# Placement of the cross-attention phase's on-chip buffers relative to the query phase's staging buffers

A Trainium2 kernel in raw Bass, reviewed for correctness before it was run.

## The reference

~~~python
import numpy as np
import jax
import jax.numpy as jnp
def _softmax(x, axis=-1):
    return jax.nn.softmax(x, axis=axis)
def _gelu(x):
    return jax.nn.gelu(x, approximate=True)
def _silu(x):
    return jax.nn.silu(x)
def _sigmoid(x):
    return jax.nn.sigmoid(x)
def _layernorm(x, axis=-1, eps=1e-05):
    m = jnp.mean(x, axis=axis, keepdims=True)
    v = jnp.var(x, axis=axis, keepdims=True)
    return (x - m) / jnp.sqrt(v + eps)
def _scatter_add(tgt, idx, src, axis=0):
    return tgt.at[idx].add(src)
def _segment_sum(src, seg, n):
    return jax.ops.segment_sum(src, seg, n)
kernel_name = 'mk_decoder_preln_d1_seqx_r8_a9c4f9'
def setup_inputs(seed: int=0):
    np.random.seed(seed)
    _w = jnp.asarray
    def _rec_inputs():
        import jax
        import jax.numpy as jnp
        _rk = jax.random.key(seed)
        x = -0.0002928 + 1 * jax.random.normal(jax.random.fold_in(_rk, 1), (32, 100, 256), jnp.float32)
        _lenS = 100 - jax.random.randint(jax.random.fold_in(_rk, 7), (32,), 0, max(1, 100 // 4) + 1, jnp.int32)
        _lenS2 = 1444 - jax.random.randint(jax.random.fold_in(_rk, 8), (32,), 0, max(1, 1444 // 4) + 1, jnp.int32)
        _ctx_512P = jax.random.normal(jax.random.fold_in(_rk, 11), (32, 16, 64), jnp.float32)
        _ctx_512c = jax.random.dirichlet(jax.random.fold_in(_rk, 511), 0.3 * jnp.ones((16,), jnp.float32), (32, 1444))
        _ctx_512t = jnp.einsum('bsk,bkd->bsd', _ctx_512c, _ctx_512P)
        _ctx_512t = _ctx_512t * jax.lax.rsqrt(jnp.mean(jnp.square(_ctx_512t)) + 1e-12) * 0.953939
        ctx_512 = 0.000227908 + 0.99994 * (_ctx_512t + 0.3 * jax.random.normal(jax.random.fold_in(_rk, 611), (32, 1444, 64), jnp.float32))
        return (x, ctx_512)
    x, ctx_512 = _rec_inputs()
    def _L0_attn_setup():
        import jax, jax.numpy as jnp
        import numpy as np
        B, S, E, H = (2, 256, 256, 16)
        HD = E // H
        EPS = 1e-05
        def _retention(x, Wq, bq, Wk, bk, Wv, bv, Wg, bg, Wo, bo, gn_w, gn_b, decay):
            b, s, e = x.shape
            h = decay.shape[0]
            hd = e // h
            scaling = hd ** (-0.5)
            def heads(t):
                return t.reshape(b, s, h, hd).transpose(0, 2, 1, 3)
            q = heads((x @ Wq + bq) * scaling)
            k = heads(x @ Wk + bk)
            v = heads(x @ Wv + bv)
            idx = jnp.arange(s)
            diff = idx[:, None] - idx[None, :]
            causal = diff >= 0
            diff_c = jnp.where(causal, diff, 0).astype(jnp.float32)
            D = jnp.where(causal[None], jnp.exp(decay[:, None, None] * diff_c[None]), 0.0)
            ret = jnp.einsum('bhid,bhjd->bhij', q, k) * D[None]
            scale = jnp.clip(jnp.abs(jax.lax.stop_gradient(ret).sum(-1, keepdims=True)), 1.0, None)
            ret = ret / scale
            attn = jnp.einsum('bhij,bhjd->bhid', ret, v)
            attn = attn.transpose(0, 2, 1, 3).reshape(b, s, e)
            g = attn.reshape(b, s, h, hd)
            mu = g.mean(-1, keepdims=True)
            var = g.var(-1, keepdims=True)
            g = (g - mu) / jnp.sqrt(var + EPS)
            g = g.reshape(b, s, e) * gn_w + gn_b
            gate = jax.nn.silu(x @ Wg + bg)
            return gate * g @ Wo + bo
        key = jax.random.key(seed)
        ks = jax.random.split(key, 12)
        std = 0.02
        def lin(k, din, dout):
            kw, kb = jax.random.split(k)
            W = jax.random.normal(kw, (din, dout), jnp.float32) * std
            b = jnp.zeros((dout,), jnp.float32)
            return (W, b)
        x = jax.random.normal(ks[0], (B, S, E), jnp.float32)
        Wq, bq = lin(ks[1], E, E)
        Wk, bk = lin(ks[2], E, E)
        Wv, bv = lin(ks[3], E, E)
        Wg, bg = lin(ks[4], E, E)
        Wo, bo = lin(ks[5], E, E)
        gn_w = jnp.ones((E,), jnp.float32)
        gn_b = jnp.zeros((E,), jnp.float32)
        decay = jnp.log(1.0 - 2.0 ** (-5.0 - jnp.arange(H, dtype=jnp.float32)))
        return dict(x=x, Wq=Wq, bq=bq, Wk=Wk, bk=bk, Wv=Wv, bv=bv, Wg=Wg, bg=bg, Wo=Wo, bo=bo, gn_w=gn_w, gn_b=gn_b, decay=decay)
    _L0_attn_all = _L0_attn_setup()
    _L0_attn_in = {k: v for k, v in _L0_attn_all.items() if k in ('Wq', 'bq', 'Wk', 'bk', 'Wv', 'bv', 'Wg', 'bg', 'Wo', 'bo', 'gn_w', 'gn_b', 'decay')}
    del _L0_attn_all
    def _L0_xattn_setup():
        import jax, jax.numpy as jnp
        import numpy as np
        B, S, L = (2, 128, 128)
        DIM_Q, H, K, D_C, D_CQ, R = (256, 16, 128, 64, 192, 64)
        def _rope_tables(length, dim):
            inv = 1.0 / 10000.0 ** (jnp.arange(0, dim, 2, dtype=jnp.float32) / dim)
            f = jnp.arange(length, dtype=jnp.float32)[:, None] * inv[None, :]
            sin = jnp.repeat(jnp.sin(f), 2, axis=-1)
            cos = jnp.repeat(jnp.cos(f), 2, axis=-1)
            return (sin, cos)
        def _rotate_half(x):
            half = x.shape[-1] // 2
            return jnp.concatenate([-x[..., half:], x[..., :half]], axis=-1)
        def _apply_rope(x, sin, cos):
            return x * cos + _rotate_half(x) * sin
        key = jax.random.key(seed)
        ks = jax.random.split(key, 8)
        return {'hidden_q': jax.random.normal(ks[0], (B, S, DIM_Q), jnp.float32), 'kv_c': jax.random.normal(ks[1], (B, L, D_C), jnp.float32), 'Wq': jax.random.normal(ks[2], (H * K, DIM_Q), jnp.float32) / np.sqrt(DIM_Q).astype(np.float32), 'w_kc_q': jax.random.normal(ks[3], (H, K, D_CQ), jnp.float32) / np.sqrt(K).astype(np.float32), 'w_kc_kv': jax.random.normal(ks[4], (H, K, D_C), jnp.float32) / np.sqrt(K).astype(np.float32), 'W_qr': jax.random.normal(ks[5], (H, D_CQ, R), jnp.float32) / np.float32(np.sqrt(D_CQ) * np.sqrt(R)), 'W_kr': jax.random.normal(ks[6], (H, D_C, R), jnp.float32) / np.sqrt(D_C).astype(np.float32), 'Wo': jax.random.normal(ks[7], (DIM_Q, H * K), jnp.float32) / np.sqrt(H * K).astype(np.float32)}
    _L0_xattn_all = _L0_xattn_setup()
    _L0_xattn_in = {k: v for k, v in _L0_xattn_all.items() if k in ('Wq', 'w_kc_q', 'w_kc_kv', 'W_qr', 'W_kr', 'Wo')}
    del _L0_xattn_all
    def _L0_ffn_setup():
        import jax, jax.numpy as jnp
        import numpy as np
        EPS = 1e-08
        def _quantize(w):
            gamma = jnp.mean(jnp.abs(w))
            return jnp.clip(jnp.round(w / (gamma + EPS)), -1.0, 1.0)
        def _bitlinear(x, w):
            return jnp.matmul(x, _quantize(w).T)
        key = jax.random.key(seed)
        k1, k2, k3, k4 = jax.random.split(key, 4)
        d, h = (256, 704)
        x = jax.random.normal(k1, (4, 256, d), dtype=jnp.float32)
        w1 = jax.random.normal(k2, (h, d), dtype=jnp.float32)
        w2 = jax.random.normal(k3, (h, d), dtype=jnp.float32)
        w3 = jax.random.normal(k4, (d, h), dtype=jnp.float32)
        return {'x': x, 'w1': w1, 'w2': w2, 'w3': w3}
    _L0_ffn_all = _L0_ffn_setup()
    _L0_ffn_in = {k: v for k, v in _L0_ffn_all.items() if k in ('w1', 'w2', 'w3')}
    del _L0_ffn_all
    return {'x': x, 'ctx_512': ctx_512, 'L0_attn_Wq': _L0_attn_in['Wq'], 'L0_attn_bq': _L0_attn_in['bq'], 'L0_attn_Wk': _L0_attn_in['Wk'], 'L0_attn_bk': _L0_attn_in['bk'], 'L0_attn_Wv': _L0_attn_in['Wv'], 'L0_attn_bv': _L0_attn_in['bv'], 'L0_attn_Wg': _L0_attn_in['Wg'], 'L0_attn_bg': _L0_attn_in['bg'], 'L0_attn_Wo': _L0_attn_in['Wo'], 'L0_attn_bo': _L0_attn_in['bo'], 'L0_attn_gn_w': _L0_attn_in['gn_w'], 'L0_attn_gn_b': _L0_attn_in['gn_b'], 'L0_attn_decay': _L0_attn_in['decay'], 'L0_xattn_Wq': _L0_xattn_in['Wq'], 'L0_xattn_w_kc_q': _L0_xattn_in['w_kc_q'], 'L0_xattn_w_kc_kv': _L0_xattn_in['w_kc_kv'], 'L0_xattn_W_qr': _L0_xattn_in['W_qr'], 'L0_xattn_W_kr': _L0_xattn_in['W_kr'], 'L0_xattn_Wo': _L0_xattn_in['Wo'], 'L0_ffn_w1': _L0_ffn_in['w1'], 'L0_ffn_w2': _L0_ffn_in['w2'], 'L0_ffn_w3': _L0_ffn_in['w3']}
def reference(x, ctx_512, L0_attn_Wq, L0_attn_bq, L0_attn_Wk, L0_attn_bk, L0_attn_Wv, L0_attn_bv, L0_attn_Wg, L0_attn_bg, L0_attn_Wo, L0_attn_bo, L0_attn_gn_w, L0_attn_gn_b, L0_attn_decay, L0_xattn_Wq, L0_xattn_w_kc_q, L0_xattn_w_kc_kv, L0_xattn_W_qr, L0_xattn_W_kr, L0_xattn_Wo, L0_ffn_w1, L0_ffn_w2, L0_ffn_w3):
    import jax
    import jax.numpy as jnp
    def _L0_attn_ref(x, Wq, bq, Wk, bk, Wv, bv, Wg, bg, Wo, bo, gn_w, gn_b, decay):
        import jax, jax.numpy as jnp
        import numpy as np
        B, S, E, H = (2, 256, 256, 16)
        HD = E // H
        EPS = 1e-05
        def _retention(x, Wq, bq, Wk, bk, Wv, bv, Wg, bg, Wo, bo, gn_w, gn_b, decay):
            b, s, e = x.shape
            h = decay.shape[0]
            hd = e // h
            scaling = hd ** (-0.5)
            def heads(t):
                return t.reshape(b, s, h, hd).transpose(0, 2, 1, 3)
            q = heads((x @ Wq + bq) * scaling)
            k = heads(x @ Wk + bk)
            v = heads(x @ Wv + bv)
            idx = jnp.arange(s)
            diff = idx[:, None] - idx[None, :]
            causal = diff >= 0
            diff_c = jnp.where(causal, diff, 0).astype(jnp.float32)
            D = jnp.where(causal[None], jnp.exp(decay[:, None, None] * diff_c[None]), 0.0)
            ret = jnp.einsum('bhid,bhjd->bhij', q, k) * D[None]
            scale = jnp.clip(jnp.abs(jax.lax.stop_gradient(ret).sum(-1, keepdims=True)), 1.0, None)
            ret = ret / scale
            attn = jnp.einsum('bhij,bhjd->bhid', ret, v)
            attn = attn.transpose(0, 2, 1, 3).reshape(b, s, e)
            g = attn.reshape(b, s, h, hd)
            mu = g.mean(-1, keepdims=True)
            var = g.var(-1, keepdims=True)
            g = (g - mu) / jnp.sqrt(var + EPS)
            g = g.reshape(b, s, e) * gn_w + gn_b
            gate = jax.nn.silu(x @ Wg + bg)
            return gate * g @ Wo + bo
        return _retention(x, Wq, bq, Wk, bk, Wv, bv, Wg, bg, Wo, bo, gn_w, gn_b, decay)
    def _L0_xattn_ref(hidden_q, kv_c, Wq, w_kc_q, w_kc_kv, W_qr, W_kr, Wo):
        import jax, jax.numpy as jnp
        import numpy as np
        B, S, L = (2, 128, 128)
        DIM_Q, H, K, D_C, D_CQ, R = (256, 16, 128, 64, 192, 64)
        def _rope_tables(length, dim):
            inv = 1.0 / 10000.0 ** (jnp.arange(0, dim, 2, dtype=jnp.float32) / dim)
            f = jnp.arange(length, dtype=jnp.float32)[:, None] * inv[None, :]
            sin = jnp.repeat(jnp.sin(f), 2, axis=-1)
            cos = jnp.repeat(jnp.cos(f), 2, axis=-1)
            return (sin, cos)
        def _rotate_half(x):
            half = x.shape[-1] // 2
            return jnp.concatenate([-x[..., half:], x[..., :half]], axis=-1)
        def _apply_rope(x, sin, cos):
            return x * cos + _rotate_half(x) * sin
        Bv, Sv, _ = hidden_q.shape
        _, Lv, _ = kv_c.shape
        q_hk = (hidden_q @ Wq.T).reshape(Bv, Sv, H, K)
        q_big = jnp.einsum('bshk,hkq->bshq', q_hk, w_kc_q)
        sin_q, cos_q = _rope_tables(Sv, D_CQ)
        q_big = _apply_rope(q_big, sin_q[None, :, None, :], cos_q[None, :, None, :])
        sin_k, cos_k = _rope_tables(Lv, D_C)
        kv_r = _apply_rope(kv_c, sin_k[None], cos_k[None])
        q_r = jnp.einsum('bshq,hqr->bhsr', q_big, W_qr)
        k_r = jnp.einsum('bld,hdr->bhlr', kv_r, W_kr)
        scores = jnp.einsum('bhsr,bhlr->bhsl', q_r, k_r)
        attn = jax.nn.softmax(scores, axis=-1)
        ctx_c = jnp.einsum('bhsl,bld->bhsd', attn, kv_r)
        ctx_lat = jnp.einsum('bhsd,hkd->bhsk', ctx_c, w_kc_kv)
        ctx = ctx_lat.transpose(0, 2, 1, 3).reshape(Bv, Sv, H * K)
        return ctx @ Wo.T
    def _L0_ffn_ref(x, w1, w2, w3):
        import jax, jax.numpy as jnp
        import numpy as np
        EPS = 1e-08
        def _quantize(w):
            gamma = jnp.mean(jnp.abs(w))
            return jnp.clip(jnp.round(w / (gamma + EPS)), -1.0, 1.0)
        def _bitlinear(x, w):
            return jnp.matmul(x, _quantize(w).T)
        x1 = _bitlinear(x, w1)
        x2 = _bitlinear(x, w2)
        hidden = jax.nn.sigmoid(x1) * x2
        return _bitlinear(hidden, w3)
    x = x + _L0_attn_ref(_layernorm(x, axis=-1), L0_attn_Wq, L0_attn_bq, L0_attn_Wk, L0_attn_bk, L0_attn_Wv, L0_attn_bv, L0_attn_Wg, L0_attn_bg, L0_attn_Wo, L0_attn_bo, L0_attn_gn_w, L0_attn_gn_b, L0_attn_decay)
    x = x + _L0_xattn_ref(_layernorm(x, axis=-1), ctx_512, L0_xattn_Wq, L0_xattn_w_kc_q, L0_xattn_w_kc_kv, L0_xattn_W_qr, L0_xattn_W_kr, L0_xattn_Wo)
    x = x + _L0_ffn_ref(_layernorm(x, axis=-1), L0_ffn_w1, L0_ffn_w2, L0_ffn_w3)
    return x
_drawn_inputs = setup_inputs
def setup_inputs(seed=0):
    import zlib
    import numpy as np
    out = dict(_drawn_inputs(seed))
    spreads = {'L0_attn_bq': (0.0, 0.1),
     'L0_attn_bk': (0.0, 0.1),
     'L0_attn_bv': (0.0, 0.1),
     'L0_attn_bg': (0.0, 0.274),
     'L0_attn_bo': (0.0, 0.1),
     'L0_attn_gn_w': (1.0, 0.6),
     'L0_attn_gn_b': (0.0, 0.8)}
    factors = {'L0_attn_decay': 5.676}
    for name, (base, spread) in spreads.items():
        noise = np.random.default_rng([zlib.crc32(name.encode()), seed]).standard_normal(out[name].shape)
        drawn = base * np.exp(spread * noise) if base else spread * noise
        out[name] = jnp.asarray(drawn.astype(out[name].dtype))
    for name, factor in factors.items():
        out[name] = (out[name] * factor).astype(out[name].dtype)
    return out
~~~

## The kernel before

This version read memory that it had not written, or went out of bounds:

~~~text
RuntimeError: Attempt to read data for sbuf tensor q_qsl (id: 89) accessed memory that's potentially conflicting with
  - x_dl (line 1251, 
~~~

Parts that the change does not touch are left out, as marked.

~~~python
from contextlib import ExitStack
import numpy as np
import concourse.bass as bass
from concourse import mybir
F32 = mybir.dt.float32
F32R = mybir.dt.float32r
ALU = mybir.AluOpType
ACT = mybir.ActivationFunctionType
AX = mybir.AxisListType
B, S, E = 32, 100, 256
H, HD = 16, 16
L, DC = 1444, 64
K, DQ, R = 128, 192, 64
F = 704
P = 128
EC = E // P
GB = 4
NG = B // GB
GT = GB * S
EPS = 1e-5
class Signal:
    def __init__(self, ctx, nc, name, each, credit=0):
        self.sem = ctx.enter_context(nc.semaphore(name))
# ... lines 24 to 26 left out
class Transfer:
    def __init__(self, ctx, nc, name, credit=0, amount=16):
        self.sems = [ctx.enter_context(nc.semaphore(name + str(parity))) for parity in range(2)]
# ... lines 30 to 35 left out
class Ahead:
    def __init__(self, ctx, nc, name):
        self.ctx, self.nc, self.name, self.loads = ctx, nc, name, []
        self.loaded = ctx.enter_context(nc.semaphore(name + "_weights_ahead"))
    def tensor(self, name, shape, src):
        t = self.ctx.enter_context(self.nc.sbuf_tensor(f"{self.name}_{name}", shape, F32, side="right"))
# ... lines 42 to 84 left out
def phase_retention(nc, d, ahead, for_queries, made, under, rows):
    with ExitStack() as ctx:
        def sb(name, shape, dt=F32):
            return ctx.enter_context(nc.sbuf_tensor("a_" + name, shape, dt))
        def ps(name, shape):
            return ctx.enter_context(nc.psum_tensor("a_" + name, shape, F32))
# ... lines 91 to 192 left out
        N_WC = H * EC
# ... lines 194 to 211 left out
        W_ALL, LATER_ALL = 16 * len(weights), 16 * len(later_weights)
# ... lines 213 to 747 left out
HP = H // 2
MC = H * DQ // P
# ... lines 750 to 754 left out
def under_query_weights(ctx, nc):
    return {n: ctx.enter_context(nc.sbuf_tensor("a_" + n, shape, dt)) for n, shape, dt in (
# ... lines 757 to 762 left out
def query_weights(ctx, nc):
    return {n: ctx.enter_context(nc.sbuf_tensor("q_" + n, shape, dt)) for n, shape, dt in (
        ("wch", [P, EC, H * DQ], F32R), ("wcl", [P, EC, H * DQ], F32R), ("ac", [P, H, 3, DC], F32), ("beyond", [P, 128], F32),
        ("cosq", [P, 3, S], F32), ("sinq", [P, 3, S], F32))}
class QueryRows:
    def __init__(self, ctx, nc):
        def sb(name, shape, dt=F32):
            return ctx.enter_context(nc.sbuf_tensor("q_" + name, shape, dt))
# ... lines 771 to 793 left out
def phase_queries(nc, d, t, ahead, for_cross, rows, for_ffn):
    wch, wcl, ac, cosq, sinq = (t[n] for n in ("wch", "wcl", "ac", "cosq", "sinq"))
    with ExitStack() as ctx:
        def sb(name, shape, dt=F32):
            return ctx.enter_context(nc.sbuf_tensor("q_" + name, shape, dt))
        def ps(name, shape):
            return ctx.enter_context(nc.psum_tensor("q_" + name, shape, F32))
# ... lines 801 to 804 left out
        midtab = sb("midtab", [P, 2, S])
        kraw = sb("kraw", [LP, 2, LC, DC])
        kt1 = sb("kt1", [LP, LC, DC])
        kt2 = sb("kt2", [LP, LC, DC])
        qsh = sb("qsh", [P, 2, GB, 2, S], F32R)
        qsl = sb("qsl", [P, 2, GB, 2, S], F32R)
        krot = sb("krot", [LP, 2, LC, DC])
        kdiff = sb("kdiff", [LP, LC - 1, DC])
        rot = sb("rot", [P, 4, 6, GT])
        cosk, sink = ahead[0].cosk, ahead[0].sink
# ... lines 815 to 1067 left out
                        split_low(k + 1, 1 - parity)
            for_groups(dve, slot)
            low_absorbed(NG - 1, HP - 2)
            low_absorbed(NG - 1, HP - 1)
        @block.tensor
        def _(pe):
            for_ffn.wait(pe)
            for s in (q_filled, p_filled):
                pe.sem_inc(s.sem, s.credit)
            def turn_xn(k):
                pe.wait_ge(xn_ready.sem, xn_ready.at(k, GB))
                pe.wait_ge(x_low.sem, x_low.at(k - 1, EC))
                for c in range(EC):
                    for b in range(GB):
                        mm = pe.transpose(pT[:, c, b * S:(b + 1) * S], xn[:, b, c * P:(c + 1) * P], ident[0:S, 0:S])
                    mm.then_inc(xn_turned.sem, 1)
            def project(k, parity, m):
                before, c = (m - 4) // 3, (m - 4) % 3
                if c == 1 and before % 2 == 1:
                    pe.wait_ge(mid_copied.sem, mid_copied.at(k, before // 2 + 1))
                else:
                    pe.wait_ge(q_rotated.sem, q_rotated.at(k, rotations(before) + 1 + (c if before % 2 == 0 else c // 2)))
                cols = slice(m * P, (m + 1) * P)
                terms = [(w, xx, kc) for w, xx in ((wch, xh), (wch, xl), (wcl, xh)) for kc in range(EC)]
                for n, (w, xx, kc) in enumerate(terms):
                    mm = pe.matmul(pq[:, m % 4, 0:GT], w[:, kc, cols], xx[:, parity, kc],
                                   start=n == 0, stop=n == len(terms) - 1)
                mm.then_inc(q_filled.sem, 1)
            def absorb(k, p):
                pe.wait_ge(q_rotated.sem, q_rotated.at(k, rotations(p + 1)))
                if p % 2 == 1:
                    pe.wait_ge(mid_rotated.sem, mid_rotated.at(k, p // 2 + 1))
                pe.wait_ge(p_copied.sem, p_copied.at(k, p - 1))
                for j in range(3):
                    for side in range(2):
                        mm = pe.matmul(pp[DC * side:DC * side + DC, p % 2, 0:GT], ac[:, 2 * p + side, j],
                                       rot[:, p % 4, 3 * side + j], start=j == 0, stop=j == 2)
                mm.then_inc(p_filled.sem, 1)
            def slot(k, parity, more):
                pe.wait_ge(x_low.sem, x_low.at(k, EC))
                for p in range(HP):
                    for c in range(3):
                        project(k, parity, 3 * p + c)
                    if p == 0 and not is_first(k):
                        absorb(k - 1, HP - 2)
                        absorb(k - 1, HP - 1)
                    if p % 2 == 0 and p > 0:
                        absorb(k, p - 2)
                        absorb(k, p - 1)
                    if p == 4 and more:
                        turn_xn(k + 1)
            for_groups(pe, slot)
            absorb(NG - 1, HP - 2)
            absorb(NG - 1, HP - 1)
def layout_queries(i):
    wqr = i["L0_xattn_W_qr"]
    cols = []
    for h in range(H):
        e = np.arange(P) if h % 2 == 0 else np.arange(DC, DQ)
        rest = np.arange(P, DQ) if h % 2 == 0 else np.arange(DC)
        rows = np.concatenate([e, (e + DQ // 2) % DQ, rest, (rest + DQ // 2) % DQ])
        cols.append(wqr[h][rows].T)
    wqr = np.stack(cols).reshape(2, HP, R, 3, P).transpose(0, 2, 1, 3, 4).reshape(2 * R, HP, 3, P)
    wkr = np.zeros((2, R, HP, 2, DC), np.float32)
    for side in range(2):
        wkr[side, :, :, side] = np.transpose(i["L0_xattn_W_kr"][side * HP:(side + 1) * HP], (2, 0, 1))
    sin, cos = rope_tables(S, DQ)
    e = np.arange(DQ)
    turned = (sin[:, (e + DQ // 2) % DQ] * np.where(e < DQ // 2, 1, -1)).astype(np.float32)
    def by_chunk(t):
        return np.ascontiguousarray(np.concatenate([t, t], 1).T.reshape(3, P, S).transpose(1, 0, 2)).astype(np.float32)
    top, bottom = slice(0, DC), slice(DC, P)
    cosq, sinq = by_chunk(cos), by_chunk(turned)
    midtab = np.stack([np.concatenate([t[rows, 1] for t in (cosq, sinq)]) for rows in (top, bottom)], 1)
    return {
        "midtab": np.ascontiguousarray(midtab),
        "xWq": i["L0_xattn_Wq"], "w_kc_q": i["L0_xattn_w_kc_q"],
        "W_qrT": np.ascontiguousarray(wqr), "W_krT": wkr.reshape(2 * R, HP, 2 * DC),
        "cosq": cosq, "sinq": sinq, "ident": np.eye(P, dtype=np.float32),
    }
LC = 12
LP = P
LFULL = P
LREST = L - LFULL * (LC - 1)
LEFT = DC + LREST
LEND = LFULL * (LC - 1) + LEFT
QROWS = H * S
HALF = QROWS // 2
MB = 7
MR = -(-HALF // MB)
BANK = HALF // 2
PR = 4
def rows_of(c):
    return LFULL if c < LC - 1 else LEFT
def start_of(c):
    return c * LFULL
def block_rows(r):
    return min(MR, HALF - r * MR)
class Ring:
    def __init__(self, ctx, nc, name, units, first, last_units, last):
        self.units, self.last, self.where, self.last_where = units, last, {}, {}
        self.filled = [ctx.enter_context(nc.semaphore(f"{name}_filled{i}")) for i in range(2)]
        self.read = [ctx.enter_context(nc.semaphore(f"{name}_read{i}")) for i in range(3)]
        self.banks, single = {}, 0
        for u in units:
            self.banks[u] = (0, 1) if u[0] == "max" else (single % 2,)
            single += u[0] != "max"
        self.banks |= {("total", i): (i,) for i in range(2)}
        self.each = self.count(units, self.where)
        self.first = self.count(first, {})
        self.count([u for n, u in last_units], self.last_where, last_units)
    def cells(self, n, u):
        return (2, 3) if u[0] == "max" and is_at(n, -1) else self.banks[u]
    def reader(self, u):
        return 2 if u[0] == "max" else self.banks[u][0]
    def count(self, units, where, keys=None):
        totals = {("filled", i): 0 for i in range(2)} | {("read", i): 0 for i in range(3)}
        for n, u in enumerate(units):
            totals["filled", self.banks[u][-1]] += 1
            totals["read", self.reader(u)] += 2 if u[0] == "turn" else 1
            where[keys[n] if keys else u] = dict(totals)
        return totals
    def credit(self, what, i):
        return self.each[what, i] - self.first[what, i]
    def value(self, n, u, what, i):
        each = self.each[what, i]
        if isinstance(n, int) and n >= self.last:
            return (self.last + 2) * each + self.last_where[n, u][what, i]
        return n * each + (2 * each + self.where[u][what, i])
    def fill(self, n, u):
        b = self.banks[u][-1]
        return self.filled[b], self.value(n, u, "filled", b)
    def release(self, n, u):
        i = self.reader(u)
        return self.read[i], self.value(n, u, "read", i)
    def earlier(self, n, u):
        found, seen = [], []
        for b in self.cells(n, u):
            if isinstance(n, int) and n >= self.last:
                keys = [(self.last - 1, v) for v in self.units] + list(self.last_where)
                place = keys.index((n, u))
                m, v = next(key for key in reversed(keys[:place]) if b in self.banks[key[1]])
            elif isinstance(n, int):
                keys = [(m, v) for m in (n - 2, n - 1, n) for v in self.units]
                place = keys.index((n, u))
                m, v = next((key for key in reversed(keys[:place]) if b in self.cells(*key)), (None, None))
            else:
                place = self.units.index(u)
                before = [(0, v) for v in self.units[:place]]
                back, v = next(key for key in reversed([(1, v) for v in self.units] + before) if b in self.banks[key[1]])
                m = n - back
            if v not in seen and v is not None:
                seen.append(v)
                found.append(self.release(m, v))
        return found
class First:
    pass
def load_keys(queue, d, kr, n, loaded):
    rows = d["kr"][bass.ds(n, 1)].rearrange("b p (c e) -> (b p) c e", e=DC)
    steps = d["kd"][bass.ds(n, 1)].rearrange("b p (c e) -> (b p) c e", e=DC)
    queue.dma_start(kr[:, :, 0], rows).then_inc(loaded.sem, 16)
    queue.dma_start(kr[:, 1:, 1], steps).then_inc(loaded.sem, 16)
    queue.dma_start(kr[:, 0, 1], rows[:, 0]).then_inc(loaded.sem, 16)
def load_half(queue, d, t, name, n, j):
    src = d[name][bass.ds(n, 1), :, :, j].rearrange("b e u n -> (b e) u n")
    return queue.dma_start(t[DC * j:DC * j + DC].rearrange("e (u n) -> e u n", u=2).bitcast(F32), src)
def first_for_cross(ctx, nc, d):
    ahead = First()
    ahead.kr = ctx.enter_context(nc.sbuf_tensor("x_kr", [LP, LC, 2, DC], F32, side="right"))
    ahead.qm = ctx.enter_context(nc.sbuf_tensor("x_qm", [P, 2, HALF], F32R, side="right"))
    ahead.kr_loaded = Signal(ctx, nc, "x_kr_loaded", 48)
    ahead.qm_loaded = Transfer(ctx, nc, "x_qm_loaded", 0, 32)
    ahead.stored = [Signal(ctx, nc, f"q_stored{i}", 128, 64) for i in range(2)]
    ahead.k_stored = [Signal(ctx, nc, f"q_k_stored{i}", 64) for i in range(2)]
    return ahead
def rope_for_keys(ctx, nc, d):
    ahead = Ahead(ctx, nc, "r")
    ahead.cosk = ahead.tensor("cosk", [LP, LC, DC], d["cosk"])
    ahead.sink = ahead.tensor("sink", [LP, LC, DC], d["sink"])
    return ahead
def phase_cross_attention(nc, d, ahead, for_ffn, f):
    with ExitStack() as ctx:
        def sb(name, shape, dt=F32):
            return ctx.enter_context(nc.sbuf_tensor("x_" + name, shape, dt))
        def ps(name, shape):
            return ctx.enter_context(nc.psum_tensor("x_" + name, shape, F32))
        def sig(name, each, credit=0):
            return Signal(ctx, nc, "x_" + name, each, credit)
        def transfer(name, amount, credit=0):
            return Transfer(ctx, nc, "x_" + name, credit, amount)
        ident = for_ffn.ident
        wkc = sb("wkc", [K, H, DC])
        woT = sb("woT", [K, H, E])
        ones = sb("ones", [P, DC])
        onerow = sb("onerow", [P, LP], F32R)
        wco = sb("wco", [P, H // 2, E])
        kr, qm = ahead.kr, ahead.qm
        kv = sb("kv", [LP, 2, LC, DC])
        kh = sb("kh", [P, LEND], F32R)
        dh = sb("dh", [P, 2, LEND], F32R)
        prob = sb("prob", [LP, PR, QROWS])
        dl = sb("dl", [P, 2, LEND], F32R)
        qh = sb("qh", [P, 2, HALF], F32R)
        ql = sb("ql", [P, 2, HALF], F32R)
        mx = sb("mx", [MR, 2 * MB, 3])
        negm = sb("negm", [MR, 2 * MB])
        half = sb("half", [MR, 2, BANK + MR])
        mrow = sb("mrow", [2 * MB, MR], F32R)
        mq = sb("mq", [P, 2, MB * MR], F32R)
        acc = sb("acc", [LP, 2, QROWS])
        ctxs = sb("ctxs", [P, 2, BANK])
        dens = sb("dens", [P, BANK])
        few = sb("few", [S, H])
        rden = sb("rden", [P, 2, BANK])
        ctxn = sb("ctxn", [P, 2, BANK])
        xr = sb("xr", [S, 2, E])
        psc = ps("scores", [P, 2, 2, 512])
        pav = ps("context", [P, 2, 512])
        ring = ps("ring", [P, 2, 512])
        wide = iter([("max", r, 0) for r in range(0, MB, 2)] + [("max", r, 2) for r in range(MB - 1)])
        narrow = iter([(r, 1) for r in range(MB)] + [(r, 0) for r in range(1, MB, 2)] + [(MB - 1, 2)])
        order = []
        for c in range(LC):
            own = []
            if c > 0:
                r, i = next(narrow)
                own += [("half", r, i, 0), ("half", r, i, 1)]
            own += [("scores", 0), ("scores", 1)]
            if c == 2:
                own += [("den",), ("turn", 2)]
            elif c > 0:
                own.append(next(wide))
            own.append(("context",))
            if c == LC - 1:
                own += [("mT",), ("turn", 0), ("out",), ("turn", 1)]
            order.append(own)
        assert next(wide, None) is None and next(narrow, None) is None
        beside = [[u for u in own if u[0] not in ("scores", "context")] for own in order]
        units = [u for own in beside for u in own]
        first_max, *_ = [u for u in units if u[0] in ("max", "half")]
        *_, last_max = [u for u in units if u[0] == "max"]
        copied = [u for u in units if u[0] == "half" and u[3] == 1]
        def made(n, u):
            if u[0] == "turn":
                return n + (2 if u[1] < 2 else 1) <= B - 1
            return n <= B - 2 or u[0] in ("out", "den")
        def made_at(n, u):
            return made(n, u) if isinstance(n, int) else True
        ends = [(n, u) for n in (B - 2, B - 1) for u in units if made(n, u)]
        ends += [(B, ("total", 0)), (B, ("total", 1)), (B, ("out",))]
        pool_sums = (1, 2, 3, 4, 7, 8)
        rg = Ring(ctx, nc, "x_ring", units, [("turn", 0), ("turn", 1)], ends, B - 2)
        turned_to = [1 - rg.banks["den",][0], rg.banks["den",][0]]
        def wait_filled(eng, n, u):
            sem, value = rg.fill(n, u)
            wait(eng, sem, value)
        def wait_read(eng, n, u):
            sem, value = rg.release(n, u)
            wait(eng, sem, value)
        def read_sem(u):
            return rg.read[rg.reader(u)]
        memset = sig("memset", 0)
        wco_parts = sig("wco_parts_loaded", 0)
        wco_filled = sig("wco_filled", 0)
        wco_copied = sig("wco_copied", 0)
        qm_loaded, kr_loaded = ahead.qm_loaded, ahead.kr_loaded
        q_loaded = transfer("q_loaded", 64)
        steps_doubled = transfer("steps_doubled", 32)
        kv_loaded = transfer("kv_loaded", 16)
        xr_loaded = transfer("xr_loaded", 16, 16)
        m_stored = transfer("m_stored", 16)
        m_loaded = transfer("m_loaded", 32)
        x2, x2_stored = f.x2, f.x2_stored
        dh_copied = sig("step_high_copied", 3, 5)
        kh_copied = sig("keys_copied_down", 3, 5)
        max_ready = sig("maxima_ready", 1, 1)
        half_read = sig("copied_half_read", len(copied), len(copied))
        den_stored = sig("denominators_stored", 16, 16)
        den_loaded = sig("denominators_loaded", 16, 16)
        den_inverted = sig("denominators_inverted", 1, 1)
        rden_stored = sig("inverses_stored", 16, 16)
        rden_loaded = sig("inverses_loaded", 32, 32)
        ctx_normed = sig("context_normed", 2, 2)
        late_sums = sig("last_sums_by_vector", 0)
        last_normed = sig("last_context_normed", 0)
        s_filled = sig("scores_filled", 2 * LC)
        exp_done = sig("exp_done", 2 * LC, 2)
        av_done = sig("context_added", LC, 3)
        acc_done = sig("sums_added", LC - 1, 3)
        ctx_saved = sig("context_saved", 1)
        span = [(start_of(4 * i), start_of(4 * i + 3) + rows_of(4 * i + 3)) for i in range(3)]
        def keys_of(r, i):
            ends = (0, 512 if r % 2 == 0 else (L - 512) // 2, L - 512, L)
            return ends[i], ends[i + 1]
        block = ctx.enter_context(nc.Block())
        N_MEMSET = 8
        def in_turn(eng, slot):
            slot(-1, 1)
            slot(0, 0)
            with eng.Fori(0, (B - 4) // 2) as i:
                for parity in (1, 0):
                    slot(i * 2 + (2 - parity), parity)
            slot(B - 3, 1)
            slot(B - 2, 0)
            slot(B - 1, 1)
        @block.sync
        def _(sp):
            def load_kr(n):
                wait_filled(sp, n - 2, ("turn", 2))
                load_keys(sp, d, kr, n, kr_loaded)
            def double_steps(n, parity):
                wait_read(sp, n - 1, ("turn", 2))
                for t in (dh, dl):
                    sp.dma_start(t[0:DC, parity].bitcast(F32), t[DC:P, parity].bitcast(F32)
                                 ).then_inc(steps_doubled.sems[parity], 16)
            def load_kv(n, parity):
                wait(sp, av_done.sem, av_done.at(n - 1, 0))
                sp.dma_start(kv[:, parity].rearrange("p c e -> p (c e)"),
                             d["kr"][bass.ds(n, 1)].rearrange("b p e -> (b p) e")).then_inc(kv_loaded.sems[parity], 16)
            def load_qm(n, parity):
                if isinstance(n, int) and n >= 2 or not isinstance(n, int):
                    sp.wait_ge(max_ready.sem, max_ready.at(n - 3, 1))
                for j in range(2):
                    load_half(sp, d, qm[:, parity], "qh", n, j).then_inc(qm_loaded.sems[parity], 16)
            def load_q(n, parity):
                wait(sp, s_filled.sem, s_filled.at(n - 1, 0))
                for t, name in ((qh, "qh"), (ql, "ql")):
                    for j in range(2):
                        load_half(sp, d, t[:, parity], name, n, j).then_inc(q_loaded.sems[parity], 16)
            def load_xr(n, parity):
                wait_read(sp, n - 1, ("out",))
                sp.dma_start(xr[:, parity], d["x1"][bass.ds(n, 1)].rearrange("b s e -> (b s) e")
                             ).then_inc(xr_loaded.sems[parity], 16)
            def store_x2(n, parity):
                wait_read(sp, n + 1, ("out",))
                sp.dma_start(d["x2"][bass.ds(n, 1)].rearrange("b s e -> (b s) e"), x2[:, parity]
                             ).then_inc(x2_stored.sems[parity], 16)
            def load_m(n, parity):
                wait_read(sp, n - 1, ("mT",))
                sp.dma_start(d["m"][parity], mrow[:].bitcast(F32)).then_inc(m_stored.sems[parity], 16)
                sp.wait_ge(m_stored.sems[parity], m_stored.done(n, parity))
                for j in range(2):
                    sp.dma_start(mq[DC * j:DC * j + 1, parity].bitcast(F32),
                                 d["m"][parity, MB * j:MB * j + MB].rearrange("r m -> (r m)").unsqueeze(0)
                                 ).then_inc(m_loaded.sems[parity], 16)
            def invert(n):
                wait_read(sp, n, ("den",))
                sp.dma_start(d["den"].rearrange("(s n) -> s n", s=4), dens[0:P:P // 4]
                             ).then_inc(den_stored.sem, 16)
                sp.wait_ge(den_stored.sem, den_stored.at(n, 16))
                sp.dma_start(few[:], d["den"].rearrange("(a b) -> a b", b=H)).then_inc(den_loaded.sem, 16)
                sp.wait_ge(den_inverted.sem, den_inverted.at(n, 1))
                sp.dma_start(d["rden"].rearrange("(a b) -> a b", b=H), few[:]).then_inc(rden_stored.sem, 16)
                sp.wait_ge(rden_stored.sem, rden_stored.at(n, 16))
                for s in range(2):
                    sp.dma_start(rden[DC * s:DC * s + DC].rearrange("e j n -> e (j n)"),
                                 d["rden"][s * HALF:(s + 1) * HALF].unsqueeze(0).broadcast_to([DC, HALF])
                                 ).then_inc(rden_loaded.sem, 16)
            def slot(n, parity):
                last = is_at(n, B - 1)
                further = not last and not is_at(n, B - 2)
                if not last:
                    load_q(n + 1, 1 - parity)
                    load_kv(n + 1, 1 - parity)
                if not is_at(n, -1):
                    load_xr(n, parity)
                if not (isinstance(n, int) and n < 2):
                    store_x2(n - 2, parity)
                if further:
                    load_qm(n + 2, parity)
                if not is_at(n, -1):
                    invert(n)
                if further:
                    load_kr(n + 2)
                if not last:
                    double_steps(n + 1, 1 - parity)
                    load_m(n + 1, 1 - parity)
            def open_ffn():
                for g in range(2):
                    for n in (g * GB + GB - 2, g * GB + GB - 1):
                        sp.wait_ge(x2_stored.sems[n % 2], x2_stored.done(n, n % 2))
                    sp.dma_start(f.x[:, g], d["x2"][g * GB:g * GB + GB].rearrange("b s e -> s b e")
                                 ).then_inc(f.x_loaded.sems[g], 16)
            def load_w3():
                w3 = woT[:, 0:FC]
                whole = F // FM
                sp.wait_ge(f.constants.sem, 2)
                for to, src in ((w3[0:FM, 0:whole], d["w3T"][0:whole * FM].rearrange("(c p) e -> p c e", p=FM)),
                                (w3[0:F - whole * FM, whole], d["w3T"][whole * FM:F])):
                    sp.dma_start(to, src).then_inc(f.loaded.sem, 16)
            for parity in range(2):
                sp.sem_inc(x2_stored.sems[parity], x2_stored.credit)
                sp.sem_inc(xr_loaded.sems[parity], xr_loaded.credit)
            ahead.last_stores(sp)
            sp.dma_start(wkc[:], d["w_kc_kv"].rearrange("h k e -> k h e")).then_inc(wco_parts.sem, 16)
            sp.dma_start(woT[:], d["xWoT"].rearrange("(h k) e -> k h e", k=K)).then_inc(wco_parts.sem, 16)
            for transfer_done, each in ((den_stored, 16), (den_loaded, 16), (rden_stored, 16), (rden_loaded, 32)):
                sp.sem_inc(transfer_done.sem, each)
            sp.wait_ge(memset.sem, N_MEMSET)
            slot(-1, 1)
            for buf in range(2):
                sp.wait_ge(ahead.stored[buf].sem, ahead.stored[buf].at(NG - 1, 128))
                sp.wait_ge(ahead.k_stored[buf].sem, ahead.k_stored[buf].at(NG - 1, 64))
            slot(0, 0)
            load_w3()
            slot(1, 1)
            with sp.Fori(1, (B - 2) // 2) as i:
                for parity in range(2):
                    slot(i * 2 + parity, parity)
            slot(B - 2, 0)
# ... lines 1478 to 1482 left out
        def _(pool):
# ... lines 1484 to 1500 left out
            def slot(n, parity):
# ... lines 1502 to 1509 left out
                for k, c in enumerate(chunks):
                    rows = LFULL if c < LC - 1 else LREST
                    pool.wait_ge(exp_done.sem, exp_done.at(n, 2 * c + 2))
                    first = prob[0:rows, 0] if c == 1 else acc[0:rows, parity]
                    if c > 1:
                        pool.wait_ge(acc_done.sem, acc_done.at(n, k))
                    pool.tensor_tensor(acc[0:rows, parity], first, prob[0:rows, c % PR],
                                       ALU.add).then_inc(acc_done.sem, 1)
                    if is_at(n, B - 1) and c == 2:
# ... lines 1519 to 1526 left out
        def _(act):
# ... lines 1528 to 1530 left out
            def exponentials(n, c, u):
                rows = rows_of(c)
                if u == 0:
                    act.wait_ge(av_done.sem, av_done.at(n, c - 3))
                    if is_at(n, B - 1) and c - PR in (5, 6):
                        act.wait_ge(late_sums.sem, 1)
                    elif is_at(n, B - 1) and c - PR > 6:
                        act.wait_ge(acc_done.sem, acc_done.at(n, pool_sums.index(c - PR) + 1))
                    else:
                        act.wait_ge(acc_done.sem, acc_done.at(n, max(c - 4, 1) if c >= PR else c - 3))
                act.wait_ge(s_filled.sem, s_filled.at(n, 2 * c + u + 1))
                act.activation(prob[0:rows, c % PR, u * HALF:(u + 1) * HALF].rearrange("p (j s) -> p j s", j=2),
                               psc[0:rows, u, :, 0:BANK], ACT.Exp).then_inc(exp_done.sem, 1)
            def copy_turn(n, parity, i):
# ... lines 1545 to 1605 left out
        def _(dve):
# ... lines 1607 to 1731 left out
            def late_sum(k, c):
# ... lines 1733 to 1736 left out
                else:
                    dve.wait_ge(late_sums.sem, k)
                first = prob[0:rows, (c - 1) % PR] if k == 0 else acc[0:rows, 0]
                dve.tensor_tensor(acc[0:rows, 0], first, prob[0:rows, c % PR], ALU.add).then_inc(late_sums.sem, 1)
            def open_ffn(c):
                if c == 0:
# ... lines 1743 to 1778 left out
        def _(pe):
# ... lines 1780 to 1815 left out
            def left_context(n, parity):
                if is_at(n, B - 1):
                    pe.wait_ge(exp_done.sem, exp_done.at(n, 2 * LC))
                for s in range(2):
                    for j in range(2):
                        at = DC * j
                        cols = slice(s * HALF + j * BANK, s * HALF + (j + 1) * BANK)
                        mm = pe.matmul(pav[DC * s:DC * s + DC, j, 0:BANK], kv[at:at + LREST, parity, LC - 1],
                                       prob[at:at + LREST, (LC - 1) % PR, cols],
                                       start=False, stop=True, skip_group_check=True)
                mm.then_inc(av_done.sem, 1)
            def context(n, parity, c):
# ... lines 1828 to 1832 left out
                for j in range(2):
                    for s in range(2):
                        cols = slice(s * HALF + j * BANK, s * HALF + (j + 1) * BANK)
                        mm = pe.matmul(pav[DC * s:DC * s + DC, j, 0:BANK], kv[0:rows, parity, c],
                                       prob[0:rows, c % PR, cols], start=c == 0, stop=c == LC - 2)
                mm.then_inc(av_done.sem, 1)
            def turn(bank, i):
# ... lines 1840 to 1845 left out
            def make(n, parity, u):
# ... lines 1847 to 1858 left out
                elif u[0] == "den":
# ... lines 1860 to 1863 left out
                    for q in range(4):
                        mm = pe.matmul(ring[wide_as * q:wide_as * (q + 1), bank, 0:cols], ones[0:LP, 0:wide_as],
                                       acc[0:LP, 1 - parity, q * BANK:q * BANK + cols], start=True, stop=True)
                elif u[0] == "total":
                    if u[1] == 0:
                        pe.wait_ge(acc_done.sem, acc_done.at(n - 1, len(pool_sums)))
                        pe.wait_ge(late_sums.sem, 4)
                    terms = [(LP, 1 - parity), (LFULL, parity)]
                    for rows, part in terms:
                        for s in range(2):
# ... lines 1874 to 1955 left out
def layout_cross(i):
# ... lines 1957 to 1959 left out
    def by_row(t):
        out = np.zeros((LP, LC, DC), np.float32)
        out[:, :LC - 1] = t[:LFULL * (LC - 1)].reshape(LFULL, LC - 1, DC)
        out[0:LREST, LC - 1] = out[DC:LEFT, LC - 1] = t[LFULL * (LC - 1):]
# ... lines 1964 to 1966 left out
FC = 6
FM = -(-F // FC)
FW_EPS = 1e-8
# ... lines 1970 to 1977 left out
class Opening:
    def __init__(self, ctx, nc, ahead):
        def sb(name, shape, dt=F32):
            return ctx.enter_context(nc.sbuf_tensor("f_" + name, shape, dt))
# ... lines 1982 to 2017 left out
def phase_ffn(nc, d, ahead, f):
    with ExitStack() as ctx:
        def sb(name, shape, dt=F32):
            return ctx.enter_context(nc.sbuf_tensor("f_" + name, shape, dt))
        def ps(name, shape):
            return ctx.enter_context(nc.psum_tensor("f_" + name, shape, F32))
# ... lines 2024 to 2221 left out
def build(nc, d):
    for name, shape in (("x1", (B, S, E)), ("x2", (B, S, E)), ("qh", (B, DC, 2, 2, BANK)), ("ql", (B, DC, 2, 2, BANK)),
                        ("kr", (B, LP, LC * DC)), ("kd", (B, LP, (LC - 1) * DC)), ("m", (2, 2 * MB, MR)),
                        ("den", (QROWS,)), ("rden", (QROWS,))):
        d[name] = nc.dram_tensor("scratch_" + name, shape, F32, kind="Internal").ap()
    with ExitStack() as whole:
# ... lines 2228 to 2243 left out
def kernel(**inputs):
# ... lines 2245 to 2252 left out
    for name, a in arrays.items():
        a = np.ascontiguousarray(a)
        given["in_" + name] = a
        d[name] = nc.dram_tensor("in_" + name, a.shape, mybir.dt.from_np(a.dtype), kind="ExternalInput").ap()
    d["out"] = nc.dram_tensor("out_0", (B, S, E), F32, kind="ExternalOutput").ap()
# ... lines 2258 to 2261 left out
~~~

## The change

The query phase's final stores still read the `q_qsh` and `q_qsl` staging buffers after cross-attention has started. The change allocates the large `prob` buffer after `mq` instead of between `dh` and `dl`. Buffers filled in the opening slot (key steps, queries, maxima) then sit at lower addresses, and `prob`, first written by the exponentials of slot 0, takes the higher range. No instruction, shape or semaphore changes.

~~~diff
--- before.py
+++ after.py
@@ -1264,17 +1264,17 @@
         kr, qm = ahead.kr, ahead.qm
         kv = sb("kv", [LP, 2, LC, DC])
         kh = sb("kh", [P, LEND], F32R)
         dh = sb("dh", [P, 2, LEND], F32R)
-        prob = sb("prob", [LP, PR, QROWS])
         dl = sb("dl", [P, 2, LEND], F32R)
         qh = sb("qh", [P, 2, HALF], F32R)
         ql = sb("ql", [P, 2, HALF], F32R)
         mx = sb("mx", [MR, 2 * MB, 3])
         negm = sb("negm", [MR, 2 * MB])
         half = sb("half", [MR, 2, BANK + MR])
         mrow = sb("mrow", [2 * MB, MR], F32R)
         mq = sb("mq", [P, 2, MB * MR], F32R)
+        prob = sb("prob", [LP, PR, QROWS])
         acc = sb("acc", [LP, 2, QROWS])
         ctxs = sb("ctxs", [P, 2, BANK])
         dens = sb("dens", [P, BANK])
         few = sb("few", [S, H])
~~~

## The check

The check is the build for the chip, then a run in the instruction-level simulator with its race detector on. The run must end, and the outputs must be finite and agree with the reference within bounds. The ways it can end:

A. it passes
B. a data race: two accesses to the same memory (SBUF, PSUM or DRAM) that nothing orders, a PSUM bank conflict among them
C. a semaphore race: a wait that different increments can meet, or an increment or clear that is not ordered with a wait and can change what the wait sees
D. deadlock or hang: instructions wait on each other for ever, whether the build finds the cycle, the simulator stops, or the run times out
E. NaN or inf turns up in an output or on the way
F. wrong values: finite, but they differ from the reference by more than the check allows
G. a read of memory that was never written or still holds another tile's data, or an access out of bounds
H. the build refuses the kernel: no space, an operand or instruction that the hardware rules do not allow, or a check of the builder such as low-precision accumulation
I. the chip stops the program with an error

## The review, before the run

The diff only reorders one stack allocation, so the question is which bytes of the query phase lie under each cross-attention buffer, and when each is first written.

**Addresses.** Bytes per partition, counted from `wkc` and ignoring padding: `kv` ends at 35584, `kh` at 41616, `dh` at 53680. `prob` is 4·1600·4 = 25600 bytes.
- Before: `prob` 53680–79280, `dl` 79280–91344, `qh`/`ql` to 104144, `mx`, `negm`, `half` and `mrow` to 108948, `mq` to 115388.
- After: `dl` 53680–65744, `qh`/`ql` to 78544, `mx` and `negm` to 78768, `half` to 82888, `mrow` to 83348, `mq` to 89788, `prob` 89788–115388.
- `acc` and everything above it stay in place, and the total is unchanged. Space is therefore no new risk.

**The reported conflict.** `q_qsl` overlapped the old `dl` range, so it starts below 91344. `dl` is filled from the first key turns, which need only the prefetched `kr`. It can be written within a few microseconds, while `ahead.last_stores(sp)` is still reading. `dl` now lies at least 13 KB below its old range. For it to touch a `q_qsl` that reached the old range, that 6400-byte buffer would have to start below 65744 and end above 79280, which is impossible. The reported pair is closed.

**What covers the staging buffers now.** The two are adjacent, 6400 bytes each, with `qsh` first. Candidates are `half`, `mrow`, `mq` and `prob`, possibly `ql`.
- `qh`, `ql` and `mq` are loaded by `sp` after it issues `last_stores`. The second-parity halves are loaded from `slot(0, 0)` on, after the explicit `ahead.stored` waits.
- `prob` is first written by `act.activation(prob[0:rows, ...` in slot 0. That needs `s_filled`, which should follow the batch-0 query and maximum loads issued after the stores.
- Unless an opening memset writes one of them first, `half` and `mx` are written during slot −1, after the first scores for the maximum, which is later than `dl` was.

**Least trusted place.** The `ahead.stored` waits stand after `slot(-1, 1)` and, in the printed lines, only on `sp`. The Trainium skill, "DMA: Bandwidth & Descriptors", says that issue order on one queue does not prove an earlier DMA has finished and that only its completion semaphore does. The first write of `prob`, or of `half`, therefore has no visible semaphore path from the last store. A strict detector could call that a race.

The eight opening memsets are also not shown. One of them on `mq`, `half` or `negm` would land at 78712–89788 before the stores have read and would repeat the same class of error with another name. These points stay open because the omitted lines decide them.

**Newly covered low region.** `dl`, `qh` and `ql` now lie over what `prob` covered. Apart from the staging pair, the readers there are query-phase engine instructions rather than trailing stores. `dh` and `kh` already write early beside that region.

**Counts.** Semaphore increments, waits and credits are untouched, including `exp_done`, `acc_done`, `av_done` and the ring. `prob` still rotates over `PR = 4`. ACT waits for `av_done.at(n, c - 3)` and the sum of chunk `c - 4` before reuse. The last batch has its own `late_sums` branch.

**Shapes and uninitialised reads.** The slices of `prob` are unchanged: `LEFT` = 100 rows are written for the last chunk, and `left_context` reads 0–35 and 64–99. `acc` takes 36 rows there. All are written.

**PSUM, dtypes and operand rules.** Banks, accumulation flags and F32R types are the same. The offset 89788 is a multiple of 4. Start partitions do not move.

**Numerics.** No arithmetic changes.

The move removes the proven conflict and groups buffers by when they are first written. The remaining doubts concern timing and omitted opening code.

Chances: A 0.50, B 0.17, C 0.02, D 0.03, E 0.01, F 0.03, G 0.21, H 0.02, I 0.01.

Forecast: A.

## The result

The version read memory that it had not written, or went out of bounds.

~~~text
RuntimeError: Attempt to read data for sbuf tensor q_qsh (id: 88) accessed memory that's potentially conflicting with
  - x_mx (line 1251, 
~~~

## The repair

A later version passed the same check. Against the failing version:

~~~diff
--- before.py
+++ after.py
@@ -1262,24 +1262,24 @@
         onerow = sb("onerow", [P, LP], F32R)
         wco = sb("wco", [P, H // 2, E])
         kr, qm = ahead.kr, ahead.qm
         kv = sb("kv", [LP, 2, LC, DC])
         kh = sb("kh", [P, LEND], F32R)
         dh = sb("dh", [P, 2, LEND], F32R)
         dl = sb("dl", [P, 2, LEND], F32R)
         qh = sb("qh", [P, 2, HALF], F32R)
         ql = sb("ql", [P, 2, HALF], F32R)
+        prob = sb("prob", [LP, PR, QROWS])
         mx = sb("mx", [MR, 2 * MB, 3])
         negm = sb("negm", [MR, 2 * MB])
         half = sb("half", [MR, 2, BANK + MR])
         mrow = sb("mrow", [2 * MB, MR], F32R)
         mq = sb("mq", [P, 2, MB * MR], F32R)
-        prob = sb("prob", [LP, PR, QROWS])
         acc = sb("acc", [LP, 2, QROWS])
         ctxs = sb("ctxs", [P, 2, BANK])
         dens = sb("dens", [P, BANK])
         few = sb("few", [S, H])
         rden = sb("rden", [P, 2, BANK])
         ctxn = sb("ctxn", [P, 2, BANK])
         xr = sb("xr", [S, 2, E])
         psc = ps("scores", [P, 2, 2, 512])
         pav = ps("context", [P, 2, 512])
~~~

## Which parts matter

Each of these was run through the same check:

- only the part of the repair at lines 1271 to 1271 (from `mx = sb("mx", [MR, 2 * MB, 3])`) of the failing version: was refused by the build ("ValueError: Tensor name 'x_prob' already used (TensorDebugInfo(tensor_name='x_prob', format='NHC', shape=VecI64([128, 4, 1600]))) /   line 2259, in kernel: build(nc, d) /   line 2243, in build: phase_cross_attention(nc, d, for_cross, for_ffn, opening)")

## Why

**The fault.** `mx` moved down onto a staging buffer that the query phase was still reading. The tool names the pair: a read of `q_qsh` met bytes that `x_mx` had taken. The lines behind it are the move of `prob = sb("prob", [LP, PR, QROWS])` to just after `mq`. The five buffers `mx`, `negm`, `half`, `mrow` and `mq` all lay above `prob` before, so each dropped by 4·1600·4 = 25600 bytes.

**Arithmetic.** Offsets are bytes per partition from `wkc`, ignoring padding.
- Before the change, `mx` started at 104144. `q_qsl` overlapped `dl` (79280–91344), so it ended below 91344 + 6400 = 97744. `mx` was clear.
- After it, `mx` is at 78544–78712. For `q_qsh` (6400 bytes) to touch it, `q_qsh` must start between 72144 and 78712.
- `q_qsl` is the next allocation, so the pair runs from below 78712 to somewhere between 84944 and 91512.
- That span covers `negm`, `half` and `mrow` whole, and the start of `mq`. `mx` is only the pair reported.

**Order of events.** `sp` calls `ahead.last_stores(sp)`, then `slot(-1, 1)`, and only after that waits on `ahead.stored`. Nothing shown makes another engine wait for those stores before it works on batch 0's maxima.

The maxima of batch 0 do not need `sp` to load their main inputs. Its slots call `load_qm(n + 2, parity)` and `load_kr(n + 2)` from n = −1, so they begin at batch 1. Batch 0 uses the prefetched `ahead.qm` and `ahead.kr`. `mx` can therefore be written while `q_qsh` is still being read.

**The repair.** It moves `prob` to just after `ql`. `prob` then takes 78544–104144, and `mx` to `mq` return to 104144–115388, their addresses before the change. The staging pair ends below 91512, so these five are clear by at least 12632 bytes. `dl`, `qh` and `ql` keep the addresses of the failing version, so `dl` stays clear of both staging buffers.

What now lies over the staging pair is `prob`, and possibly part of `ql`. `prob` is first written by the exponentials of slot 0, which wait on `s_filled`. `load_q(0)` for those scores is issued by `sp` after `last_stores`.

This cures the reported overlap and passed the check with the race detector on. It adds no wait. No line shown proves that the last store has completed before the first write of `prob`, so safety there may rest on omitted lines.

**Parts.** The added line alone was refused because the name `x_prob` was used twice. That says nothing about the fault. The two edits are one move, and the deletion alone was not run. No line of the repair is unrelated.

**Not settled.**
- The reading instruction is in omitted lines; a store from `last_stores` is the likely one.
- The writer of `mx` may be an opening memset or the first maximum.
- The exact base of the query phase is not shown.
- Making the early writers wait for `ahead.stored` would be another repair, not run.

## On a chip

Probably real on a chip: an early write to `mx`, `half` or their neighbours could replace query values before the store has read them, and wrong values would reach the `qh` or `ql` scratch. This rests on the code, which shows no wait between the two, and on the Trainium skill's "Trainium Architecture — The Big Picture", which calls unsynchronised concurrent access to the same memory a real hazard. Whether the chip's timing would hit it is not shown.

## The review in hindsight

The review placed the buffers correctly and showed that `dl` was clear. It missed the fault in two steps.

First, "Candidates are `half`, `mrow`, `mq` and `prob`, possibly `ql`" leaves out `mx`, which lies between `ql` and `half` in its own address list. The old error allowed `q_qsh` to start anywhere from 66480 to 84944, a range that contains `mx`.

Second, "`half` and `mx` are written during slot −1, after the first scores for the maximum, which is later than `dl` was" offers a later write in place of an ordered one, without naming a semaphore. `load_qm(n + 2, parity)` and `load_kr(n + 2)` start at batch 1, so batch 0's maxima run on prefetched data. The `ahead.stored` waits come after `slot(-1, 1)` and, in the printed lines, only on `sp`. Those printed lines were enough to see that `mx` and `half` had no visible wait behind the stores.

The least trusted place was the right one. The review said that `half` had no visible semaphore path from the last store, and that a memset on a neighbouring buffer would repeat "the same class of error with another name". It still forecast A, with 0.21 on G. The doubt that decided the run was left open and outweighed by the closed `dl` pair.

## What to carry to other kernels

When an allocation moves on a stack, every buffer between its old and new place moves too. Recompute all their ranges against whatever is still being read beneath, not only the pair that the last error named. For each buffer in the contested range, find its first write and the wait that places it after the last read; "written later" is not such a wait. Before an engine instruction overwrites a DMA source, check that the DMA's completion is proved on a path that reaches the new writer.
